# A change to a kernel

A Trainium2 kernel in raw Bass. Each change is traced through the code before it is run; then its result is given, and at the end why.

## The inputs

The reference program's inputs, by name, type and shape:

~~~text
L0_attn_x: float32 [8, 512, 256]
L0_attn_Wq: float32 [256, 256]
L0_attn_Wk: float32 [256, 256]
L0_attn_Wv: float32 [256, 256]
L0_attn_Wo: float32 [256, 256]
L0_ffn_wq_gate: int32 [704, 256]
L0_ffn_s_gate: float32 [704]
L0_ffn_wq_up: int32 [704, 256]
L0_ffn_s_up: float32 [704]
L0_ffn_wq_down: int32 [256, 704]
L0_ffn_s_down: float32 [256]
L1_attn_ln_w: float32 [256]
L1_attn_ln_b: float32 [256]
L1_attn_W_in: float32 [256, 1288]
L1_attn_dt_bias: float32 [8]
L1_attn_A_log: float32 [8]
L1_attn_D: float32 [8]
L1_attn_norm_w: float32 [512]
L1_attn_W_out: float32 [512, 256]
L1_attn_fc1_w: float32 [256, 1024]
L1_attn_fc1_b: float32 [1024]
L1_attn_fc2_w: float32 [1024, 256]
L1_attn_fc2_b: float32 [256]
L1_ffn_gate_w: float32 [704, 256]
L1_ffn_up_w: float32 [704, 256]
L1_ffn_down_w: float32 [256, 704]
L1_ffn_gate_s: float32 [704]
L1_ffn_up_s: float32 [704]
L1_ffn_down_s: float32 [256]
~~~

## The kernel

This version passes the check below. Parts that the changes do not touch are left out, as marked.

~~~python
from contextlib import ExitStack
import numpy as np
import concourse.bass as bass
from concourse import mybir
ALU = mybir.AluOpType
ACT = mybir.ActivationFunctionType
F32 = mybir.dt.float32
F16 = mybir.dt.float16
I32 = mybir.dt.int32
P = 128
NB, S, D = 8, 512, 256
KD = D // P
NT = S // P
HID = 704
NPAIR = HID // P
NMIX = NPAIR
NUP = 2 * NPAIR + 1
HALF = P // 2
DI, DXB, NH, HD = 512, 128, 8, 64
NG = 2
GH = NH // NG
INTER = 1024
KI = DI // P
KF = INTER // P
CZ, CX, CDT, CC = 0, DI, DI + 2 * DXB, DI + 2 * DXB + NH
NSMALL = 2 * DXB + NH
WIN = CC + DI
EPS = 1e-5
WS = 64.0
ZERO_POINT = 128.0
DECAY_FLOOR = -110.0
MASKED = -30000.0
SSM_DENOM = float(D) ** 0.5 / S
def at(b, per, k):
    return b * per + k
def plan(names, first):
    count, uses = [0] * 4, {}
    for i, name in enumerate(names):
        uses[name] = (first + i % 4, count[i % 4])
        count[i % 4] += 1
    return uses, {first + j: count[j] for j in range(4)}
X_USES = ([f"{w}{m}" for m in range(KD) for w in "kvq"] + [f"o{i}" for i in range(NT // 2)]
          + [f"tr{m}" for m in range(KD)] + [f"up{t}" for t in range(NUP)] + [f"dn{i}" for i in range(NT // 2)]
          + [f"hs{m}" for m in range(KD)])
SCHED = [("X", "split"), ("Z", "down"), ("X", "qkv"), ("Y", "proj"), ("Y", "gate"), ("X", "out"), ("Y", "decays"),
         ("Y", "seg", 0), ("Y", "seg", 1), ("X", "tr"), ("Y", "seg", 2), ("Y", "seg", 3), ("Y", "fc1"), ("Y", "fc2"),
         ("Y", "pairs", 0), ("X", "up", 0, 4), ("Y", "chunk", 0), ("Y", "pairs", 1), ("X", "up", 4, 6),
         ("Y", "turned", 0), ("Y", "chunk", 1), ("Y", "pairs", 2), ("X", "up", 6, 8), ("Y", "turned", 1),
         ("Y", "chunk", 2), ("Y", "pairs", 3), ("X", "up", 8, 9), ("Y", "turned", 2), ("Y", "chunk", 3),
         ("X", "up", 9, 11), ("Y", "turned", 3), ("Y", "out"), ("X", "down", 0), ("X", "down", 1), ("Y", "tr"),
         ("X", "hat"), ("Y", "up", 0, 11), ("X", "tr2")]
WEIGHT_TURN = {("Y", "proj"): ["up0"], ("Y", "seg", 0): ["dn0"], ("Y", "fc1"): ["win"], ("Y", "pairs", 1): ["fc1"],
               ("Y", "pairs", 2): ["wout"], ("Y", "pairs", 3): ["fc2"], ("Y", "out"): ["up1"], ("Y", "up", 0, 11): ["dn1"]}
Y_PARTS = {"down": lambda: [f"dn{i}" for i in range(NT // 2)],
# ... lines 55 to 61 left out
Y_USES = []
for ch, kind, *arg in [s for s in SCHED if s[0] == "Y"] + [s for s in SCHED if s[0] == "Z"]:
    Y_USES += Y_PARTS[kind](*arg)
XU, XN = plan(X_USES, 0)
YU, YN = plan(Y_USES, 4)
USES = {"X": (XU, XN), "Y": (YU, YN)}
WEIGHTS = [
# ... lines 69 to 72 left out
WIDX = {w[0]: i for i, w in enumerate(WEIGHTS)}
WIDE = ("up0", "win", "up1")
STAGE = max(k * c for n, k, c, _, _ in WEIGHTS if n in WIDE)
def same_stage_before(i):
    users = [j for j in range(i) if (WEIGHTS[j][0] in WIDE) == (WEIGHTS[i][0] in WIDE)]
    return users[-1] + 1 if users else 0
COLS = {"lnw": KD, "lnb": KD, "fc1b": KF, "normw": KI, "sup0": NUP, "sup1": NUP}
ROWS = {"dtb": NH, "alog": NH, "dskip": NH, "sdn0": D, "sdn1": D, "fc2b": D}
def build(nc, ins, out):
    with ExitStack() as ctx:
        def sb(name, shape, dt=F32):
            return ctx.enter_context(nc.sbuf_tensor(name, shape, dt))
        def sem(name):
            return ctx.enter_context(nc.semaphore(name))
        bank = [ctx.enter_context(nc.psum_tensor(f"bank{i}", [P, 512], F32)) for i in range(8)]
# ... lines 88 to 90 left out
        decay = sb("decay", [P, (NT + 1) * NH * P])
        def stage(n, k, c):
            return decay[:, 0:k * c] if n in WIDE else decay[:, STAGE:STAGE + k * c]
        col = {n: sb(f"c_{n}", [P, c]) for n, c in COLS.items()}
        row = {n: sb(f"r_{n}", [P, c]) for n, c in ROWS.items()}
        ident = sb("ident", [P, P])
        allone = sb("allone", [P, P])
        upto = sb("upto", [P, P])
        after = sb("after", [P, P])
        negid = sb("negid", [P, P], F16)
        past = sb("past", [P, GH, P], F16)
        spare = sb("spare", [P, 1])
        half = sb("half", [P, NT])
        eps, ws2_di, ws2_eps = sb("eps", [P, NT]), sb("ws2_di", [P, NT]), sb("ws2_eps", [P, NT])
        zero_point = sb("zero_point", [P, 1])
        normws = sb("normws", [P, KI])
# ... lines 107 to 115 left out
        hsh, hsl = sb("hsh", [P, KD, S], F16), sb("hsl", [P, KD, S], F16)
# ... lines 117 to 121 left out
        dtz = sb("dtz", [P, NT * NH])
        dta, dte, dtu, dtl, dtd, dtq = (sb(n, [P, NT * NH]) for n in ("dta", "dte", "dtu", "dtl", "dtd", "dtq"))
        dt = sb("dt", [P, NT, NH])
        aexp = sb("aexp", [P, NT, NH])
        decs = sb("decs", [P, 3, NT, NH])
        E = decay[:, 0:NT * NH * P].rearrange("p (c h t) -> p c h t", c=NT, h=NH)
        R = decay[:, NT * NH * P:(NT + 1) * NH * P].rearrange("p (h t) -> p h t", h=NH)
        xdt = sb("xdt", [P, 2, NH, HD])
        xw = sb("xw", [P, NH, HD])
        st = sb("st", [P, NG, GH, HD])
        yy = sb("yy", [P, 2, DI])
        sq = sb("sq", [P, DI], F16)
        ss = sb("ss", [P, NT])
# ... lines 135 to 138 left out
        F = {}
# ... lines 140 to 148 left out
        hat = F["X"]["xa"]
# ... lines 150 to 152 left out
        w_hi, w_lo = sem("w_hi"), sem("w_lo")
        consts, masks, aneg_done, normws_done, zp_done = (
            sem(n) for n in ("consts", "masks", "aneg_done", "normws_done", "zp_done"))
        xt_in, xn_in, stored = sem("xt_in"), sem("xn_in"), sem("stored")
        xh_done, xl_done, k_done, kv_done, cum_done, vh_done, vhh_done, vhl_done = (
            sem(n) for n in ("xh_done", "xl_done", "k_done", "kv_done", "cum_done", "vh_done", "vhh_done", "vhl_done"))
        C = {ch: {n: sem(f"{n}_{ch}") for n in (
            "part", "r", "stats", "mv", "ve", "rs", "xa", "th", "tl", "sg", "h", "hh", "hl")} for ch in "XY"}
        (rx2_done, vx_done, vxe_done, vy_done, hsc_done, twice_done, hat_done, x2_done, x2b_done, hs_done, hsh_done,
         hsl_done, bT_done, cT_done, xbn_done, dtz_done, z_done, absz_done, e_done, u_done, l_done, dt_step, dt_done,
         dta_done, a_done, decs_done, R_done, E_done, W_done, xdt_done, xw_done, st_step, st_done, dx_done, yi_done,
         yb_done, y_done, yg_done, ss_done, rms_step, rms_done, ygh_done, ygl_done, gl_done, glh_done, gll_done,
         m_done, yhalf_done, yout_done) = (sem(n) for n in (
             "rx2_done vx_done vxe_done vy_done hsc_done twice_done hat_done x2_done x2b_done hs_done hsh_done "
             "hsl_done bT_done cT_done xbn_done dtz_done z_done absz_done e_done u_done l_done dt_step dt_done "
             "dta_done a_done decs_done R_done E_done W_done xdt_done xw_done st_step st_done dx_done yi_done "
             "yb_done y_done yg_done ss_done rms_step rms_done ygh_done ygl_done gl_done glh_done gll_done "
             "m_done yhalf_done yout_done").split())
        RN = {"X": NT, "Y": NT}
        release = {"X": {}, "Y": {}}
        for m in range(KD):
            release["X"].update({f"k{m}": (k_done, KD, m + 1), f"v{m}": (kv_done, KD, m + 1),
# ... lines 175 to 198 left out
        def wait_before(eng, signal, b, per, k):
            if not isinstance(b, int) or b:
                eng.wait_ge(signal, at(b, per, k - per))
        def filled(eng, ch, name, b):
            k, n = USES[ch][0][name]
            eng.wait_ge(full[k], at(b, USES[ch][1][k], n + 1))
            return bank[k]
        def use(ch, name):
            return USES[ch][0][name][0]
        def per_engine(eng, phases):
            def turn(bx, by, bz):
                for step in SCHED:
                    ch, kind, *arg = step
                    b = {"X": bx, "Y": by, "Z": bz}[ch]
                    if b is not None and (ch, kind) in phases:
                        phases[ch, kind](b, *arg)
                    if isinstance(bx, int) and bx == 0 and "weight" in phases:
                        for name in WEIGHT_TURN.get(step, []):
                            phases["weight"](name)
            turn(0, None, None)
            turn(1, 0, None)
            with eng.Fori(2, NB) as i:
                turn(i, i - 1, i - 2)
            turn(None, NB - 1, NB - 2)
            turn(None, None, NB - 1)
        block = ctx.enter_context(nc.Block())
        @block.sync
        def _(sp):
            def load_x(b):
                wait_before(sp, xl_done, b, 1, 1)
                sp.dma_start(xt[:], ins["xt"][bass.ds(b, 1)].rearrange("o (k p) s -> (o p) k s", p=P)).then_inc(xt_in, 16)
                wait_before(sp, C["X"]["r"], b, RN["X"], NT // 2)
                sp.dma_start(xn[:], ins["x"][bass.ds(b, 1)].rearrange("o (i p) d -> (o p) i d", p=P)).then_inc(xn_in, 16)
            def store(b):
                sp.wait_ge(yout_done, b + 1)
                sp.dma_start(out[bass.ds(b, 1)].rearrange("o (i p) d -> (o p) i d", p=P), yout[:]).then_inc(stored, 16)
            load_x(0)
            for i, (n, k, c, integer, _) in enumerate(WEIGHTS):
                if same_stage_before(i):
                    sp.wait_ge(w_lo, same_stage_before(i))
                dst = stage(n, k, c)
                sp.dma_start(dst.bitcast(I32) if integer else dst, ins[n]).then_inc(w_in[n not in WIDE], 16)
                if n == "up0":
                    for m in COLS:
                        sp.dma_start(col[m][:], ins[m]).then_inc(rows_in, 16)
                    for m in ROWS:
                        sp.dma_start(row[m][:], ins[m].partition_broadcast(P)).then_inc(rows_in, 16)
                if n == "win":
                    load_x(1)
            load_x(2)
            with sp.Fori(3, NB) as b:
                load_x(b)
                store(b - 3)
            for b in range(NB - 3, NB):
                store(b)
            sp.wait_ge(stored, 16 * NB + 1)
        @block.tensor
        def _(pe):
            def fill(ch, name, b):
                k, n = USES[ch][0][name]
                before = [u for u in USES[ch][0] if USES[ch][0][u] == (k, (n - 1) % USES[ch][1][k])][0]
                signal, per, which = release[ch][before]
                if n:
                    pe.wait_ge(signal, at(b, per, which))
                else:
                    wait_before(pe, signal, b, per, which)
                return bank[k]
            def three(dst, lh, ll, rh, rl, first=True, last=True, shared=False):
                nc.tensor.matmul(dst, lh, rh, start=first, stop=False, skip_group_check=shared)
                nc.tensor.matmul(dst, lh, rl, start=False, stop=False, skip_group_check=shared)
                return nc.tensor.matmul(dst, ll, rh, start=False, stop=last, skip_group_check=shared)
            def product(dst, lh, ll, rh, rl, tiles):
                for n, k in enumerate(tiles):
                    last = three(dst, lh(k), ll(k), rh(k), rl(k), n == 0, n == len(tiles) - 1)
                return last
            def chan_tile(dst, w, c0, act_h, act_l, m=P):
                return product(dst, lambda k: hi[w][:, k, c0:c0 + m], lambda k: lo[w][:, k, c0:c0 + m],
                               lambda k: act_h[:, k, :], lambda k: act_l[:, k, :], range(KD))
            def tok_tile(dst, i, act_h, act_l, w, c0, n, tiles):
                return product(dst, lambda k: act_h[:, k, i * P:(i + 1) * P], lambda k: act_l[:, k, i * P:(i + 1) * P],
                               lambda k: hi[w][:, k, c0:c0 + n], lambda k: lo[w][:, k, c0:c0 + n], tiles)
            def transposes(ch, b, names, src):
                for m in range(KD):
                    dst = fill(ch, names[m], b)
                    for i in range(NT):
                        last = nc.tensor.transpose(dst[:, i * P:(i + 1) * P], src[:, i, m * P:(m + 1) * P], ident[:])
                    last.then_inc(full[use(ch, names[m])], 1)
# ... lines 286 to 300 left out
            def attn_out(b):
                if isinstance(b, int) and b == 0:
                    pe.wait_ge(w_lo, WIDX["wo"] + 1)
                for i in range(NT // 2):
                    dst = fill("X", f"o{i}", b)
                    rows_of_two(dst, i, vhh, vhl, "wo", KD, lambda k: pe.wait_ge(vhl_done, at(b, KD, k + 1))
                                ).then_inc(full[use("X", f"o{i}")], 1)
            def x_tr(b):
                pe.wait_ge(C["X"]["xa"], at(b, 1, 1))
                transposes("X", b, ["tr0", "tr1"], F["X"]["xa"])
            def up(ch, w):
                def go(b, a, e):
                    if isinstance(b, int) and b == 0:
                        pe.wait_ge(w_lo, WIDX[w] + 1)
                    pe.wait_ge(C[ch]["tl"], at(b, KD, KD))
                    for t in range(a, e):
                        dst = fill(ch, f"up{t}", b)
                        chan_tile(dst[:], w, t * P, F[ch]["th"], F[ch]["tl"]).then_inc(full[use(ch, f"up{t}")], 1)
                return go
            def down(ch, w, b, i):
                if isinstance(b, int) and b == 0:
                    pe.wait_ge(w_lo, WIDX[w] + 1)
                dst = fill(ch, f"dn{i}", b)
                rows_of_two(dst, i, F[ch]["hh"], F[ch]["hl"], w, NPAIR + 1,
                            lambda k: pe.wait_ge(C[ch]["hl"], at(b, NPAIR + 1, k + 1))).then_inc(
                    full[use(ch, f"dn{i}")], 1)
            def x_down(b, i):
                down("X", "dn0", b, i)
            def z_down(b):
                for i in range(NT // 2):
                    down("Y", "dn1", b, i)
            def x_tr2(b):
                pe.wait_ge(hat_done, at(b, 1, 1))
                transposes("X", b, ["hs0", "hs1"], hat)
            def proj(b):
                if isinstance(b, int) and b == 0:
                    pe.wait_ge(w_lo, len(WEIGHTS))
                pe.wait_ge(hsl_done, at(b, KD, KD))
                dst = fill("Y", "bt", b)
                chan_tile(dst[:], "win", CX + DXB, hsh, hsl).then_inc(full[use("Y", "bt")], 1)
                for j in range(GH):
                    dst = fill("Y", f"ct{j}", b)
                    chan_tile(dst[:], "win", CC + j * P, hsh, hsl).then_inc(full[use("Y", f"ct{j}")], 1)
                for i in range(NT):
                    dst = fill("Y", f"sm{i}", b)
                    tok_tile(dst[:, 0:NSMALL], i, hsh, hsl, "win", CX, NSMALL, range(KD)).then_inc(
                        full[use("Y", f"sm{i}")], 1)
            def decays(b):
                dst = fill("Y", "cum", b)
                pe.wait_ge(a_done, at(b, 1, 1))
                av = aexp[:].rearrange("p c h -> p (c h)")
                nc.tensor.matmul(dst[:, 0:NT * NH], upto[:], av, start=True, stop=True)
                nc.tensor.matmul(dst[:, NT * NH:2 * NT * NH], allone[:], av, start=True, stop=True)
                nc.tensor.matmul(dst[:, 2 * NT * NH:3 * NT * NH], after[:], av, start=True, stop=True).then_inc(
                    full[use("Y", "cum")], 1)
            def gate(b):
                for i in range(NT):
                    dst = fill("Y", f"z{i}", b)
                    tok_tile(dst[:], i, hsh, hsl, "win", CZ, DI, range(KD)).then_inc(full[use("Y", f"z{i}")], 1)
            def seg(b, c):
                for g in range(NG):
                    dst = fill("Y", f"seg{c}_{g}", b)
                    if g == 0:
                        pe.wait_ge(R_done, at(b, NT, c + 1))
                    nc.tensor.matmul(dst[:], after[:], R[:, g * GH:(g + 1) * GH, :], start=True, stop=False)
                    nc.tensor.matmul(dst[:], negid[:], past[:], start=False, stop=True).then_inc(
                        full[use("Y", f"seg{c}_{g}")], 1)
            def pairs(b, c):
                tok_part = slice(c * P, (c + 1) * P)
                for g in range(NG):
                    dst = fill("Y", f"g{c}_{g}", b)
                    if g == 0:
                        pe.wait_ge(cT_done, at(b, GH, GH))
                        pe.wait_ge(bT_done, at(b, 1, 1))
                    part = slice(g * HD, (g + 1) * HD)
                    nc.tensor.matmul(dst[:], bT[part, tok_part], cT[part, :, tok_part], start=True, stop=True).then_inc(
                        full[use("Y", f"g{c}_{g}")], 1)
            def chunk(b, c):
                tok_part = slice(c * P, (c + 1) * P)
                dst = fill("Y", f"yi{c}", b)
                pe.wait_ge(xdt_done, at(b, NT, c + 1))
                pe.wait_ge(W_done, at(b, NT * NG, (c + 1) * NG))
                for h in range(NH):
                    last = nc.tensor.matmul(dst[:, h * HD:(h + 1) * HD], E[:, c, h, :], xdt[:, c % 2, h, :],
                                            start=True, stop=True)
                last.then_inc(full[use("Y", f"yi{c}")], 1)
                if c < NT - 1:
                    dst = fill("Y", f"ds{c}", b)
                    pe.wait_ge(xw_done, at(b, NT - 1, c + 1))
                    pe.wait_ge(xbn_done, at(b, NT, c + 1))
                    nc.tensor.matmul(dst[:], xbn[:, c, DXB:2 * DXB], xw[:].rearrange("p h d -> p (h d)"),
                                     start=True, stop=True).then_inc(full[use("Y", f"ds{c}")], 1)
                if c:
                    dst = fill("Y", f"yx{c}", b)
                    pe.wait_ge(st_done, at(b, NT - 1, c))
                    d4 = dst[:].rearrange("p (g j d) -> p g j d", g=NG, j=GH)
                    for j in range(GH):
                        last = nc.tensor.matmul(d4[:, :, j, :], cT[:, j, tok_part], st[:, :, j, :],
                                                start=True, stop=True)
                    last.then_inc(full[use("Y", f"yx{c}")], 1)
            def turned(b, c):
                dst = fill("Y", f"ty{c}", b)
                pe.wait_ge(yg_done, at(b, NT, c + 1))
                for k in range(KI):
                    last = nc.tensor.transpose(dst[:, k * P:(k + 1) * P], yy[:, c % 2, k * P:(k + 1) * P], ident[:])
                last.then_inc(full[use("Y", f"ty{c}")], 1)
            def fc1(b):
                for t in range(KF):
                    dst = fill("Y", f"f{t}", b)
                    chan_tile(dst[:], "fc1", t * P, hsh, hsl).then_inc(full[use("Y", f"f{t}")], 1)
            def fc2(b):
                for i in range(NT // 2):
                    dst = fill("Y", f"m{i}", b)
                    rows_of_two(dst, i, glh, gll, "fc2", KF, lambda k: pe.wait_ge(gll_done, at(b, KF, k + 1))
                                ).then_inc(full[use("Y", f"m{i}")], 1)
            def y_out(b):
                for i in range(NT):
                    dst = fill("Y", f"o{i // 2}", b) if i % 2 == 0 else dst
                    pe.wait_ge(ygl_done, at(b, NT, i + 1))
                    last = tok_tile(dst[:, i % 2 * D:(i % 2 + 1) * D], i, ygh, ygl, "wout", 0, D, range(KI))
                    if i % 2:
                        last.then_inc(full[use("Y", f"o{i // 2}")], 1)
            def y_tr(b):
                pe.wait_ge(C["Y"]["xa"], at(b, 1, 1))
                transposes("Y", b, ["tq0", "tq1"], F["Y"]["xa"])
            pe.wait_ge(masks, 5)
            pe.wait_ge(w_lo, WIDX["wqkv"] + 1)
            per_engine(pe, {
                ("X", "qkv"): qkv, ("X", "out"): attn_out, ("X", "tr"): x_tr, ("X", "up"): up("X", "up0"),
                ("X", "down"): x_down, ("X", "tr2"): x_tr2, ("Y", "proj"): proj, ("Y", "gate"): gate,
                ("Y", "decays"): decays, ("Y", "seg"): seg, ("Y", "pairs"): pairs, ("Y", "chunk"): chunk,
                ("Y", "turned"): turned, ("Y", "fc1"): fc1, ("Y", "fc2"): fc2, ("Y", "out"): y_out,
                ("Y", "tr"): y_tr, ("Y", "up"): up("Y", "up1"), ("Z", "down"): z_down})
        @block.scalar
        def _(act):
            def weight(name):
                i = WIDX[name]
                n, k, c, integer, scale = WEIGHTS[i]
                act.wait_ge(w_in[n not in WIDE], 16 * sum((w[0] in WIDE) == (n in WIDE) for w in WEIGHTS[:i + 1]))
                src, dst = stage(n, k, c), hi[n][:].rearrange("p k c -> p (k c)")
                if n == "wout":
# ... lines 442 to 450 left out
                last.then_inc(w_hi, 1)
            def split(b):
                act.wait_ge(xt_in, at(b, 16, 16))
                nc.scalar.copy(xh[:], xt[:]).then_inc(xh_done, 1)
            def qkv(b):
                for m in range(KD):
                    src = filled(act, "X", f"k{m}", b)
# ... lines 458 to 461 left out
            def split_tr(ch, names):
                def go(b):
                    for m in range(KD):
                        src = filled(act, ch, names[m], b)
                        nc.scalar.copy(F[ch]["th"][:, m, :], src[:]).then_inc(C[ch]["th"], 1)
                return go
            def up(ch, scales):
                def go(b, a, e):
                    f = F[ch]
                    for t in range(a, e):
                        p0, p1 = (0, P) if t < 2 * NPAIR else (HALF, P)
                        pair = t // 2 if t < 2 * NPAIR else NPAIR
                        if t % 2 == 0:
                            src = filled(act, ch, f"up{t}", b)
                            if pair:
                                act.wait_ge(C[ch]["h"], at(b, NPAIR + 1, pair))
                            if t < 2 * NPAIR:
                                nc.scalar.activation(f["sg"][:], src[:], ACT.Silu,
                                                     scale=col[scales][:, t:t + 1]).then_inc(C[ch]["sg"], 1)
                            else:
                                nc.scalar.activation(f["sg"][HALF:P, :], src[0:HALF, :], ACT.Silu,
                                                     scale=col[scales][0:HALF, t:t + 1]).then_inc(C[ch]["sg"], 1)
                        if t % 2 or t == 2 * NPAIR:
                            act.wait_ge(C[ch]["h"], at(b, NPAIR + 1, pair + 1))
                            nc.scalar.copy(f["hh"][p0:P, pair, :], f["h32"][p0:P, pair % 2, :]).then_inc(C[ch]["hh"], 1)
                return go
            def x_tr2(b):
                for m in range(KD):
                    src = filled(act, "X", f"hs{m}", b)
                    nc.scalar.activation(hs32[:, m, :], src[:], ACT.Identity, bias=col["lnb"][:, m:m + 1],
                                         scale=col["lnw"][:, m:m + 1]).then_inc(hs_done, 1)
            def proj(b):
                src = filled(act, "Y", "bt", b)
                nc.scalar.activation(bT[:], src[:], ACT.Copy, scale=1 / WS).then_inc(bT_done, 1)
                for j in range(GH):
                    src = filled(act, "Y", f"ct{j}", b)
                    nc.scalar.activation(cT[:, j, :], src[:], ACT.Copy, scale=1 / WS).then_inc(cT_done, 1)
                for i in range(NT):
                    src = filled(act, "Y", f"sm{i}", b)
                    nc.scalar.activation(xbn[:, i, :], src[:, 0:2 * DXB], ACT.Copy, scale=1 / WS).then_inc(xbn_done, 1)
                act.preload_act_table_set("natural_log_exp_and_others")
                act.wait_ge(absz_done, at(b, 1, 1))
                nc.scalar.activation(dte[:], dta[:], ACT.Exp, scale=-1.0).then_inc(e_done, 1)
                act.wait_ge(u_done, at(b, 1, 1))
                nc.scalar.activation(dtl[:], dtu[:], ACT.Ln).then_inc(l_done, 1)
            def decays(b):
                src = filled(act, "Y", "cum", b)
                nc.scalar.activation(decs[:].rearrange("p w c h -> p (w c h)"), src[:, 0:3 * NT * NH], ACT.Exp).then_inc(
                    decs_done, 1)
            def gate(b):
                for i in range(NT):
                    src = filled(act, "Y", f"z{i}", b)
                    nc.scalar.activation(zs[:, i, :], src[:], ACT.Silu, scale=1 / WS).then_inc(z_done, 1)
            def seg(b, c):
                for g in range(NG):
                    src = filled(act, "Y", f"seg{c}_{g}", b)
                    nc.scalar.activation(E[:, c, g * GH:(g + 1) * GH, :].rearrange("p h t -> p (h t)"), src[:],
                                         ACT.Exp).then_inc(E_done, 1)
# ... lines 520 to 546 left out
        def _(dve):
# ... lines 548 to 571 left out
            def low(out, src, high):
                return v.tensor_tensor(out, src, high, ALU.subtract)
# ... lines 574 to 589 left out
            def split(b):
                dve.wait_ge(xh_done, at(b, 1, 1))
                low(xl[:], xt[:], xh[:]).then_inc(xl_done, 1)
# ... lines 593 to 618 left out
            def split_tr(ch, names):
                def go(b):
                    for m in range(KD):
                        dve.wait_ge(C[ch]["th"], at(b, KD, m + 1))
                        low(F[ch]["tl"][:, m, :], bank[use(ch, names[m])][:], F[ch]["th"][:, m, :]).then_inc(
                            C[ch]["tl"], 1)
                return go
            def up(ch, scales):
                def go(b, a, e):
                    f = F[ch]
                    for t in range(a, e):
                        if t % 2 == 0 and t < 2 * NPAIR:
                            continue
                        pair = t // 2
                        p0 = 0 if t < 2 * NPAIR else HALF
                        src = filled(dve, ch, f"up{t}", b)
                        dve.wait_ge(C[ch]["sg"], at(b, NPAIR + 1, pair + 1))
                        if pair >= 2:
                            dve.wait_ge(C[ch]["hl"], at(b, NPAIR + 1, pair - 1))
                        v.scalar_tensor_tensor(out=f["h32"][p0:P, pair % 2, :], in0=src[p0:P, :],
                                               scalar=col[scales][p0:P, t:t + 1], in1=f["sg"][p0:P, :],
                                               op0=ALU.mult, op1=ALU.mult).then_inc(C[ch]["h"], 1)
                return go
# ... lines 642 to 650 left out
            def x_down(b, i):
                down("X", "sdn0", b, i)
                if i:
                    norm_stats("X", b, 1)
# ... lines 655 to 661 left out
            def x_hat(b):
                dve.wait_ge(hsc_done, at(b, 1, 1))
                normed("X", hat, hsc, hat_done)
                dve.wait_ge(twice_done, at(b, 1, 1))
                normed("X", x2, twice, x2_done)
# ... lines 667 to 672 left out
            def proj(b):
                for i in range(NT):
                    src = filled(dve, "Y", f"sm{i}", b)
                    dve.wait_ge(xbn_done, at(b, NT, i + 1))
                    v.scalar_tensor_tensor(out=dtz[:, i * NH:(i + 1) * NH], in0=src[:, 2 * DXB:NSMALL], scalar=1 / WS,
                                           in1=row["dtb"][:], op0=ALU.mult, op1=ALU.add).then_inc(dtz_done, 1)
                dve.wait_ge(dtz_done, at(b, NT, NT))
                v.scalar_tensor_tensor(out=dta[:], in0=dtz[:], scalar=-1.0, in1=dtz[:], op0=ALU.mult,
                                       op1=ALU.max).then_inc(absz_done, 1)
                dve.wait_ge(e_done, at(b, 1, 1))
                v.tensor_scalar(dtu[:], dte[:], 1.0, None, ALU.add).then_inc(u_done, 1)
                dve.wait_ge(u_done, at(b, 1, 1))
                v.tensor_scalar(dtd[:], dtu[:], -1.0, None, ALU.add).then_inc(dt_step, 1)
                dve.wait_ge(dt_step, at(b, 9, 1))
                v.tensor_scalar(dtq[:], dtd[:], -0.5, 1.0, ALU.mult, ALU.add).then_inc(dt_step, 1)
                dve.wait_ge(dt_step, at(b, 9, 2))
                v.tensor_tensor(dtq[:], dtq[:], dtd[:], ALU.mult).then_inc(dt_step, 1)
                dve.wait_ge(dt_step, at(b, 9, 3))
                dve.wait_ge(l_done, at(b, 1, 1))
                v.tensor_tensor(dtq[:], dtq[:], dtl[:], ALU.max).then_inc(dt_step, 1)
                dve.wait_ge(dt_step, at(b, 9, 4))
                v.tensor_tensor(dtq[:], dtq[:], dtd[:], ALU.min).then_inc(dt_step, 1)
                dve.wait_ge(dt_step, at(b, 9, 5))
                v.tensor_scalar(dtd[:], dtd[:], 1e-30, None, ALU.add).then_inc(dt_step, 1)
                dve.wait_ge(dt_step, at(b, 9, 6))
                v.reciprocal(dtd[:], dtd[:]).then_inc(dt_step, 1)
                dve.wait_ge(dt_step, at(b, 9, 7))
                v.scalar_tensor_tensor(out=dtq[:], in0=dtq[:], scalar=1e-30, in1=dtd[:], op0=ALU.add,
                                       op1=ALU.mult).then_inc(dt_step, 1)
                dve.wait_ge(dt_step, at(b, 9, 8))
                v.tensor_tensor(dtq[:], dtq[:], dte[:], ALU.mult).then_inc(dt_step, 1)
                dve.wait_ge(dt_step, at(b, 9, 9))
                v.scalar_tensor_tensor(out=dt[:].rearrange("p c h -> p (c h)"), in0=dtz[:], scalar=0.0, in1=dtq[:],
                                       op0=ALU.max, op1=ALU.add).then_inc(dt_done, 1)
                dve.wait_ge(dt_done, at(b, 1, 1))
                v.tensor_tensor(dta[:].rearrange("p (c h) -> p c h", c=NT), dt[:],
                                aneg[:].unsqueeze(1).to_broadcast([P, NT, NH]), ALU.mult).then_inc(dta_done, 1)
                dve.wait_ge(dta_done, at(b, 1, 1))
                v.tensor_scalar(aexp[:].rearrange("p c h -> p (c h)"), dta[:], DECAY_FLOOR, None, ALU.max).then_inc(
                    a_done, 1)
            def pairs(b, c):
                for g in range(NG):
                    src = filled(dve, "Y", f"g{c}_{g}", b)
                    dve.wait_ge(E_done, at(b, NT * NG, c * NG + g + 1))
                    w = E[:, c, g * GH:(g + 1) * GH, :].rearrange("p h t -> p (h t)")
                    v.tensor_tensor(w, src[:], w, ALU.mult).then_inc(W_done, 1)
            def chunk(b, c):
                if c < NT - 1:
                    dve.wait_ge(decs_done, at(b, 1, 1))
                    src = filled(dve, "Y", f"ds{c}", b)
                    for g in range(NG):
                        part = slice(g * HD, (g + 1) * HD)
                        own = src[part, g * GH * HD:(g + 1) * GH * HD].rearrange("p (j d) -> p j d", j=GH)
                        if c == 0:
                            last = v.tensor_copy(st[part, g, :, :], own)
                        else:
                            filled(dve, "Y", f"yx{c}", b)
                            dve.wait_ge(st_done, at(b, NT - 1, c))
                            v.tensor_tensor(st[part, g, :, :], st[part, g, :, :],
                                            decs[part, 1, c, g * GH:(g + 1) * GH].unsqueeze(2).to_broadcast([HD, GH, HD]),
                                            ALU.mult).then_inc(st_step, 1)
                            dve.wait_ge(st_step, at(b, (NT - 2) * NG, (c - 1) * NG + g + 1))
                            last = v.tensor_tensor(st[part, g, :, :], st[part, g, :, :], own, ALU.add)
                    last.then_inc(st_done, 1)
                y = yy[:, c % 2, :]
                src = filled(dve, "Y", f"yi{c}", b)
                dve.wait_ge(dx_done, at(b, NT, c + 1))
                v.tensor_tensor(y, src[:], y, ALU.add).then_inc(yi_done, 1)
                if c:
                    src = filled(dve, "Y", f"yx{c}", b)
                    s3 = src[:].rearrange("p (h d) -> p h d", h=NH)
                    v.tensor_tensor(s3, s3, decs[:, 0, c, :].unsqueeze(2).to_broadcast([P, NH, HD]),
                                    ALU.mult).then_inc(yb_done, 1)
                    dve.wait_ge(yb_done, at(b, NT - 1, c))
                    dve.wait_ge(yi_done, at(b, NT, c + 1))
                    v.tensor_tensor(y, src[:], y, ALU.add).then_inc(y_done, 1)
                    dve.wait_ge(y_done, at(b, NT - 1, c))
                dve.wait_ge(yi_done, at(b, NT, c + 1))
                dve.wait_ge(z_done, at(b, NT, c + 1))
                v.tensor_tensor(y, y, zs[:, c, :], ALU.mult).then_inc(yg_done, 1)
            def turned(b, c):
                dve.wait_ge(ygh_done, at(b, NT, c + 1))
                tok_part = slice(c * P, (c + 1) * P)
                low(ygl[:, :, tok_part], bank[use("Y", f"ty{c}")][:].rearrange("p (k t) -> p k t", k=KI),
                    ygh[:, :, tok_part]).then_inc(ygl_done, 1)
            def fc1(b):
                for t in range(KF):
                    dve.wait_ge(gl_done, at(b, KF, t + 1))
                    v.tensor_copy(glh[:, t, :], gl32[:, t % 2, :]).then_inc(glh_done, 1)
            def fc2(b):
                dve.wait_ge(x2b_done, at(b, 1, 1))
                for i in range(NT // 2):
# ... lines 765 to 783 left out
            weight("wo")
            dve.wait_ge(rows_in, 16 * (len(COLS) + len(ROWS)))
            v.tensor_scalar(normws[:], col["normw"][:], WS, None, ALU.mult).then_inc(normws_done, 1)
            dve.wait_ge(aneg_done, 1)
            v.tensor_scalar(aneg[:], aneg[:], -1.0, None, ALU.mult).then_inc(aneg_done, 1)
            per_engine(dve, {
                "weight": weight, ("X", "split"): lambda b: None if isinstance(b, int) and b == 0 else split(b),
                ("X", "qkv"): qkv, ("X", "out"): attn_out, ("X", "tr"): split_tr("X", ["tr0", "tr1"]),
                ("X", "up"): up("X", "sup0"), ("X", "down"): x_down, ("X", "hat"): x_hat, ("X", "tr2"): x_tr2,
                ("Y", "proj"): proj, ("Y", "pairs"): pairs, ("Y", "chunk"): chunk, ("Y", "turned"): turned,
                ("Y", "fc1"): fc1, ("Y", "fc2"): fc2, ("Y", "out"): y_out, ("Y", "tr"): split_tr("Y", ["tq0", "tq1"]),
                ("Y", "up"): up("Y", "sup1"), ("Z", "down"): z_down})
        @block.gpsimd
        def _(pool):
            g = nc.gpsimd
            for tile, value in ((ident, 0.0), (upto, 1.0), (after, 1.0), (negid, 0.0), (past, 1.0)):
                g.memset(tile[:], value).then_inc(consts, 1)
            pool.wait_ge(consts, 11)
            g.affine_select(out=ident[:], in_=ident[:], pattern=[[-1, P]], compare_op=ALU.not_equal, fill=1.0, base=0,
                            channel_multiplier=1).then_inc(masks, 1)
            g.affine_select(out=upto[:], in_=upto[:], pattern=[[1, P]], compare_op=ALU.is_ge, fill=0.0, base=0,
                            channel_multiplier=-1).then_inc(masks, 1)
            g.affine_select(out=after[:], in_=after[:], pattern=[[-1, P]], compare_op=ALU.is_gt, fill=0.0, base=0,
                            channel_multiplier=1).then_inc(masks, 1)
            g.affine_select(out=negid[:], in_=negid[:], pattern=[[-1, P]], compare_op=ALU.not_equal, fill=MASKED,
                            base=0, channel_multiplier=1).then_inc(masks, 1)
            g.affine_select(out=past[:], in_=past[:], pattern=[[0, GH], [-1, P]], compare_op=ALU.is_gt, fill=0.0,
                            base=0, channel_multiplier=1).then_inc(masks, 1)
            pool.wait_ge(masks, 5)
            pool.wait_ge(rows_in, 16 * (len(COLS) + len(ROWS)))
            def inv_root(ch, b, turn):
                f, c = F[ch], C[ch]
                pool.wait_ge(c["mv"], at(b, 2, turn + 1))
                g.tensor_tensor(f["ve"][:], f["mv"][:, :, 1], eps[:], ALU.add).then_inc(c["ve"], 1)
                pool.wait_ge(c["ve"], at(b, 2, turn + 1))
                g.tensor_tensor(f["rs"][:], f["ve"][:], half[:], ALU.pow).then_inc(c["rs"], 1)
            def qkv(b):
                for m in range(KD):
                    pool.wait_ge(vhh_done, at(b, KD, m + 1))
                    g.tensor_tensor(vhl[:, m, :], vh32[:, m, :], vhh[:, m, :], ALU.subtract).then_inc(vhl_done, 1)
            def up(ch):
                def go(b, a, e):
                    f = F[ch]
                    for t in range(a, e):
                        if t % 2 == 0 and t < 2 * NPAIR:
                            continue
                        pair = t // 2
                        p0 = 0 if t < 2 * NPAIR else HALF
                        pool.wait_ge(C[ch]["hh"], at(b, NPAIR + 1, pair + 1))
                        if p0:
                            pool.wait_ge(C[ch]["hl"], at(b, NPAIR + 1, pair))
                        g.tensor_tensor(f["hl"][p0:P, pair, :], f["h32"][p0:P, pair % 2, :], f["hh"][p0:P, pair, :],
                                        ALU.subtract).then_inc(C[ch]["hl"], 1)
                        if p0:
                            pool.wait_ge(C[ch]["hl"], at(b, NPAIR + 1, pair + 1))
                return go
            def x_down(b, i):
                if i == 0:
                    return
# ... lines 843 to 854 left out
                g.tensor_tensor(hsc[:], f["rs"][:], vy[:], ALU.mult).then_inc(hsc_done, 1)
            def x_hat(b):
                pool.wait_ge(x2_done, at(b, 1, 1))
                g.tensor_tensor(x2[:], x2[:], row["fc2b"][:].unsqueeze(1).to_broadcast([P, NT, D]), ALU.add).then_inc(
                    x2b_done, 1)
            def seg(b, c):
                pool.wait_ge(a_done, at(b, 1, 1))
                if c:
                    filled(pool, "Y", f"seg{c - 1}_{NG - 1}", b)
                g.tensor_tensor(R, aexp[:, c, :].unsqueeze(2).to_broadcast([P, NH, P]),
                                upto[:].unsqueeze(1).to_broadcast([P, NH, P]), ALU.mult).then_inc(R_done, 1)
            def chunk(b, c):
                x3 = xbn[:, c, 0:DXB].rearrange("p (g o d) -> p g o d", g=NG, o=1).to_broadcast([P, NG, GH, HD])
                if c == 0:
                    pool.wait_ge(xbn_done, at(b, NT, NT))
                    pool.wait_ge(dt_done, at(b, 1, 1))
                if c >= 2:
                    filled(pool, "Y", f"yi{c - 2}", b)
                    pool.wait_ge(xw_done, at(b, NT - 1, c - 1))
                g.tensor_tensor(xdt[:, c % 2].rearrange("p (g j) d -> p g j d", g=NG), x3,
                                dt[:, c, :].rearrange("p (g j o) -> p g j o", g=NG, o=1).to_broadcast([P, NG, GH, HD]),
                                ALU.mult).then_inc(xdt_done, 1)
                if c >= 2:
                    filled(pool, "Y", f"ty{c - 2}", b)
                    pool.wait_ge(ss_done, at(b, NT, c - 1))
                g.tensor_tensor(yy[:, c % 2, :].rearrange("p (g j d) -> p g j d", g=NG, j=GH), x3,
                                row["dskip"][:].rearrange("p (g j o) -> p g j o", g=NG, o=1).to_broadcast(
                                    [P, NG, GH, HD]), ALU.mult).then_inc(dx_done, 1)
                if c < NT - 1:
                    if c:
                        filled(pool, "Y", f"ds{c - 1}", b)
                    pool.wait_ge(xdt_done, at(b, NT, c + 1))
                    pool.wait_ge(decs_done, at(b, 1, 1))
                    g.tensor_tensor(xw[:], xdt[:, c % 2], decs[:, 2, c, :].unsqueeze(2).to_broadcast([P, NH, HD]),
                                    ALU.mult).then_inc(xw_done, 1)
            def turned(b, c):
                if c < NT - 1:
                    return
# ... lines 893 to 897 left out
                g.tensor_tensor(rms[:], rms[:], half[:], ALU.pow).then_inc(rms_done, 1)
            def fc1(b):
                for t in range(KF):
                    pool.wait_ge(glh_done, at(b, KF, t + 1))
                    g.tensor_tensor(gll[:, t, :], gl32[:, t % 2, :], glh[:, t, :], ALU.subtract).then_inc(gll_done, 1)
            per_engine(pool, {
                ("X", "qkv"): qkv, ("X", "out"): lambda b: inv_root("X", b, 0), ("X", "up"): up("X"),
                ("X", "down"): x_down, ("X", "hat"): x_hat, ("Y", "seg"): seg, ("Y", "chunk"): chunk,
                ("Y", "turned"): turned, ("Y", "fc1"): fc1, ("Y", "out"): lambda b: inv_root("Y", b, 0),
                ("Y", "up"): up("Y"), ("Z", "down"): lambda b: inv_root("Y", b, 1)})
def ktiles(w):
    k, c = w.shape
    if k % P:
        w = np.concatenate([w[:k // P * P], np.zeros((P - k % P, c), w.dtype), w[k // P * P:]])
    return np.ascontiguousarray(w.reshape(-1, P, c).transpose(1, 0, 2)).reshape(P, -1)
def up_order(gate, up):
    parts = []
    for t in range(NPAIR):
        parts += [gate[t * P:(t + 1) * P], up[t * P:(t + 1) * P]]
    return np.concatenate(parts + [gate[NPAIR * P:], up[NPAIR * P:]])
def columns(v):
    return np.ascontiguousarray(v.reshape(-1, P).T)
def kernel(**inputs):
# ... lines 921 to 941 left out
    ins = {n: nc.dram_tensor(f"in_{n}", v.shape, mybir.dt.from_np(v.dtype), kind="ExternalInput").ap()
           for n, v in arrays.items()}
    out = nc.dram_tensor("out", (NB, S, D), F32, kind="ExternalOutput").ap()
# ... lines 945 to 948 left out
~~~

## The check

Each version is built for the chip and then run in the instruction-level simulator with its race detector on. The run must end, and the outputs must be finite and agree with the reference within bounds. A version can fail by a data race, a semaphore race, a deadlock, NaN or inf, wrong values, a read of memory that it has not written, or a refusal by the build. The simulator fills memory that was never written with NaN and refuses most reads of bytes that still belong to an earlier tile.

## Change 1, to the kernel above

~~~diff
--- before.py
+++ after.py
@@ -42,8 +42,8 @@
 X_USES = ([f"{w}{m}" for m in range(KD) for w in "kvq"] + [f"o{i}" for i in range(NT // 2)]
           + [f"tr{m}" for m in range(KD)] + [f"up{t}" for t in range(NUP)] + [f"dn{i}" for i in range(NT // 2)]
           + [f"hs{m}" for m in range(KD)])
-SCHED = [("X", "split"), ("Z", "down"), ("X", "qkv"), ("Y", "proj"), ("Y", "gate"), ("X", "out"), ("Y", "decays"),
-         ("Y", "seg", 0), ("Y", "seg", 1), ("X", "tr"), ("Y", "seg", 2), ("Y", "seg", 3), ("Y", "fc1"), ("Y", "fc2"),
+SCHED = [("X", "split"), ("Z", "down"), ("Y", "gate"), ("Y", "proj"), ("X", "qkv"), ("Y", "decays"), ("Y", "seg", 0),
+         ("Y", "seg", 1), ("X", "out"), ("Y", "seg", 2), ("Y", "seg", 3), ("Y", "fc1"), ("X", "tr"), ("Y", "fc2"),
          ("Y", "pairs", 0), ("X", "up", 0, 4), ("Y", "chunk", 0), ("Y", "pairs", 1), ("X", "up", 4, 6),
          ("Y", "turned", 0), ("Y", "chunk", 1), ("Y", "pairs", 2), ("X", "up", 6, 8), ("Y", "turned", 1),
          ("Y", "chunk", 2), ("Y", "pairs", 3), ("X", "up", 8, 9), ("Y", "turned", 2), ("Y", "chunk", 3),
@@ -97,6 +97,7 @@
         allone = sb("allone", [P, P])
         upto = sb("upto", [P, P])
         after = sb("after", [P, P])
+        upto16, after16 = sb("upto16", [P, P], F16), sb("after16", [P, P], F16)
         negid = sb("negid", [P, P], F16)
         past = sb("past", [P, GH, P], F16)
         spare = sb("spare", [P, 1])
@@ -125,7 +126,9 @@
         aexp = sb("aexp", [P, NT, NH])
         decs = sb("decs", [P, 3, NT, NH])
         E = decay[:, 0:NT * NH * P].rearrange("p (c h t) -> p c h t", c=NT, h=NH)
-        R = decay[:, NT * NH * P:(NT + 1) * NH * P].rearrange("p (h t) -> p h t", h=NH)
+        Rh, Rl = (decay[:, (2 * NT + i) * NH * P // 2:(2 * NT + i + 1) * NH * P // 2].bitcast(F16).rearrange(
+            "p (h t) -> p h t", h=NH) for i in range(2))
+        ah, al = sb("ah", [P, NT, NH], F16), sb("al", [P, NT, NH], F16)
         xdt = sb("xdt", [P, 2, NH, HD])
         xw = sb("xw", [P, NH, HD])
         st = sb("st", [P, NG, GH, HD])
@@ -160,12 +163,12 @@
             "part", "r", "stats", "mv", "ve", "rs", "xa", "th", "tl", "sg", "h", "hh", "hl")} for ch in "XY"}
         (rx2_done, vx_done, vxe_done, vy_done, hsc_done, twice_done, hat_done, x2_done, x2b_done, hs_done, hsh_done,
          hsl_done, bT_done, cT_done, xbn_done, dtz_done, z_done, absz_done, e_done, u_done, l_done, dt_step, dt_done,
-         dta_done, a_done, decs_done, R_done, E_done, W_done, xdt_done, xw_done, st_step, st_done, dx_done, yi_done,
+         dta_done, a_done, ah_done, al_done, decs_done, Rh_done, Rl_done, E_done, W_done, xdt_done, xw_done, st_step, st_done, dx_done, yi_done,
          yb_done, y_done, yg_done, ss_done, rms_step, rms_done, ygh_done, ygl_done, gl_done, glh_done, gll_done,
          m_done, yhalf_done, yout_done) = (sem(n) for n in (
              "rx2_done vx_done vxe_done vy_done hsc_done twice_done hat_done x2_done x2b_done hs_done hsh_done "
              "hsl_done bT_done cT_done xbn_done dtz_done z_done absz_done e_done u_done l_done dt_step dt_done "
-             "dta_done a_done decs_done R_done E_done W_done xdt_done xw_done st_step st_done dx_done yi_done "
+             "dta_done a_done ah_done al_done decs_done Rh_done Rl_done E_done W_done xdt_done xw_done st_step st_done dx_done yi_done "
              "yb_done y_done yg_done ss_done rms_step rms_done ygh_done ygl_done gl_done glh_done gll_done "
              "m_done yhalf_done yout_done").split())
         RN = {"X": NT, "Y": NT}
@@ -360,9 +363,11 @@
             def seg(b, c):
                 for g in range(NG):
                     dst = fill("Y", f"seg{c}_{g}", b)
-                    if g == 0:
-                        pe.wait_ge(R_done, at(b, NT, c + 1))
-                    nc.tensor.matmul(dst[:], after[:], R[:, g * GH:(g + 1) * GH, :], start=True, stop=False)
+                    group = slice(g * GH, (g + 1) * GH)
+                    pe.wait_ge(Rh_done, at(b, NT * NG, c * NG + g + 1))
+                    nc.tensor.matmul(dst[:], after16[:], Rh[:, group, :], start=True, stop=False)
+                    pe.wait_ge(Rl_done, at(b, NT * NG, c * NG + g + 1))
+                    nc.tensor.matmul(dst[:], after16[:], Rl[:, group, :], start=False, stop=False)
                     nc.tensor.matmul(dst[:], negid[:], past[:], start=False, stop=True).then_inc(
                         full[use("Y", f"seg{c}_{g}")], 1)
             def pairs(b, c):
@@ -423,7 +428,7 @@
             def y_tr(b):
                 pe.wait_ge(C["Y"]["xa"], at(b, 1, 1))
                 transposes("Y", b, ["tq0", "tq1"], F["Y"]["xa"])
-            pe.wait_ge(masks, 5)
+            pe.wait_ge(masks, 7)
             pe.wait_ge(w_lo, WIDX["wqkv"] + 1)
             per_engine(pe, {
                 ("X", "qkv"): qkv, ("X", "out"): attn_out, ("X", "tr"): x_tr, ("X", "up"): up("X", "up0"),
@@ -710,6 +715,20 @@
                 dve.wait_ge(dta_done, at(b, 1, 1))
                 v.tensor_scalar(aexp[:].rearrange("p c h -> p (c h)"), dta[:], DECAY_FLOOR, None, ALU.max).then_inc(
                     a_done, 1)
+                dve.wait_ge(a_done, at(b, 1, 1))
+                v.tensor_copy(ah[:], aexp[:]).then_inc(ah_done, 1)
+                dve.wait_ge(ah_done, at(b, 1, 1))
+                low(al[:], aexp[:], ah[:]).then_inc(al_done, 1)
+            def seg(b, c):
+                for n in range(NG):
+                    group = slice(n * GH, (n + 1) * GH)
+                    if c:
+                        filled(dve, "Y", f"seg{c - 1}_{n}", b)
+                    else:
+                        dve.wait_ge(al_done, at(b, 1, 1))
+                        dve.wait_ge(masks, 7)
+                    v.tensor_tensor(Rl[:, group, :], al[:, c, group].unsqueeze(2).to_broadcast([P, GH, P]),
+                                    upto16[:].unsqueeze(1).to_broadcast([P, GH, P]), ALU.mult).then_inc(Rl_done, 1)
             def pairs(b, c):
                 for g in range(NG):
                     src = filled(dve, "Y", f"g{c}_{g}", b)
@@ -790,26 +809,29 @@
                 "weight": weight, ("X", "split"): lambda b: None if isinstance(b, int) and b == 0 else split(b),
                 ("X", "qkv"): qkv, ("X", "out"): attn_out, ("X", "tr"): split_tr("X", ["tr0", "tr1"]),
                 ("X", "up"): up("X", "sup0"), ("X", "down"): x_down, ("X", "hat"): x_hat, ("X", "tr2"): x_tr2,
-                ("Y", "proj"): proj, ("Y", "pairs"): pairs, ("Y", "chunk"): chunk, ("Y", "turned"): turned,
+                ("Y", "proj"): proj, ("Y", "seg"): seg, ("Y", "pairs"): pairs, ("Y", "chunk"): chunk, ("Y", "turned"): turned,
                 ("Y", "fc1"): fc1, ("Y", "fc2"): fc2, ("Y", "out"): y_out, ("Y", "tr"): split_tr("Y", ["tq0", "tq1"]),
                 ("Y", "up"): up("Y", "sup1"), ("Z", "down"): z_down})
         @block.gpsimd
         def _(pool):
             g = nc.gpsimd
-            for tile, value in ((ident, 0.0), (upto, 1.0), (after, 1.0), (negid, 0.0), (past, 1.0)):
+            for tile, value in ((ident, 0.0), (upto, 1.0), (after, 1.0), (upto16, 1.0), (after16, 1.0), (negid, 0.0),
+                                (past, 1.0)):
                 g.memset(tile[:], value).then_inc(consts, 1)
-            pool.wait_ge(consts, 11)
+            pool.wait_ge(consts, 13)
             g.affine_select(out=ident[:], in_=ident[:], pattern=[[-1, P]], compare_op=ALU.not_equal, fill=1.0, base=0,
                             channel_multiplier=1).then_inc(masks, 1)
-            g.affine_select(out=upto[:], in_=upto[:], pattern=[[1, P]], compare_op=ALU.is_ge, fill=0.0, base=0,
-                            channel_multiplier=-1).then_inc(masks, 1)
-            g.affine_select(out=after[:], in_=after[:], pattern=[[-1, P]], compare_op=ALU.is_gt, fill=0.0, base=0,
-                            channel_multiplier=1).then_inc(masks, 1)
+            for tile in (upto, upto16):
+                g.affine_select(out=tile[:], in_=tile[:], pattern=[[1, P]], compare_op=ALU.is_ge, fill=0.0, base=0,
+                                channel_multiplier=-1).then_inc(masks, 1)
+            for tile in (after, after16):
+                g.affine_select(out=tile[:], in_=tile[:], pattern=[[-1, P]], compare_op=ALU.is_gt, fill=0.0, base=0,
+                                channel_multiplier=1).then_inc(masks, 1)
             g.affine_select(out=negid[:], in_=negid[:], pattern=[[-1, P]], compare_op=ALU.not_equal, fill=MASKED,
                             base=0, channel_multiplier=1).then_inc(masks, 1)
             g.affine_select(out=past[:], in_=past[:], pattern=[[0, GH], [-1, P]], compare_op=ALU.is_gt, fill=0.0,
                             base=0, channel_multiplier=1).then_inc(masks, 1)
-            pool.wait_ge(masks, 5)
+            pool.wait_ge(masks, 7)
             pool.wait_ge(rows_in, 16 * (len(COLS) + len(ROWS)))
             def inv_root(ch, b, turn):
                 f, c = F[ch], C[ch]
@@ -858,12 +880,15 @@
                 g.tensor_tensor(x2[:], x2[:], row["fc2b"][:].unsqueeze(1).to_broadcast([P, NT, D]), ALU.add).then_inc(
                     x2b_done, 1)
             def seg(b, c):
-                pool.wait_ge(a_done, at(b, 1, 1))
-                if c:
-                    filled(pool, "Y", f"seg{c - 1}_{NG - 1}", b)
-                g.tensor_tensor(R, aexp[:, c, :].unsqueeze(2).to_broadcast([P, NH, P]),
-                                upto[:].unsqueeze(1).to_broadcast([P, NH, P]), ALU.mult).then_inc(R_done, 1)
-            def chunk(b, c):
+                for n in range(NG):
+                    group = slice(n * GH, (n + 1) * GH)
+                    if c:
+                        filled(pool, "Y", f"seg{c - 1}_{n}", b)
+                    else:
+                        pool.wait_ge(ah_done, at(b, 1, 1))
+                    g.tensor_tensor(Rh[:, group, :], ah[:, c, group].unsqueeze(2).to_broadcast([P, GH, P]),
+                                    upto16[:].unsqueeze(1).to_broadcast([P, GH, P]), ALU.mult).then_inc(Rh_done, 1)
+            def pairs(b, c):
                 x3 = xbn[:, c, 0:DXB].rearrange("p (g o d) -> p g o d", g=NG, o=1).to_broadcast([P, NG, GH, HD])
                 if c == 0:
                     pool.wait_ge(xbn_done, at(b, NT, NT))
@@ -902,7 +927,7 @@
                     g.tensor_tensor(gll[:, t, :], gl32[:, t % 2, :], glh[:, t, :], ALU.subtract).then_inc(gll_done, 1)
             per_engine(pool, {
                 ("X", "qkv"): qkv, ("X", "out"): lambda b: inv_root("X", b, 0), ("X", "up"): up("X"),
-                ("X", "down"): x_down, ("X", "hat"): x_hat, ("Y", "seg"): seg, ("Y", "chunk"): chunk,
+                ("X", "down"): x_down, ("X", "hat"): x_hat, ("Y", "seg"): seg, ("Y", "pairs"): pairs,
                 ("Y", "turned"): turned, ("Y", "fc1"): fc1, ("Y", "out"): lambda b: inv_root("Y", b, 0),
                 ("Y", "up"): up("Y"), ("Z", "down"): lambda b: inv_root("Y", b, 1)})
 def ktiles(w):
~~~

### Trace

1. Hunks in order.
- SCHED: Y gate now precedes Y proj, X qkv follows them, and X out and X tr move later. `Y_USES` is rebuilt, so Y bank slots 4 to 7 shift.
- New `upto16` and `after16`, [128,128] F16.
- R (4 KiB per partition) becomes `Rh` and `Rl`, F16 views of the tail of `decay`. New `ah`, `al`, [128,4,8] F16.
- R_done becomes Rh_done and Rl_done, with ah_done and al_done added.
- PE seg: three matmuls per group, with waits per group.
- PE start wait on masks is 7.
- DVE proj adds the ah/al split. DVE gains seg, which writes `Rl`, and its phase table gets the entry.
- Pool: 7 memsets, consts 13, 7 selects, masks 7.
- Pool seg writes `Rh` per group. Pool's chunk body moves to pairs, and its phase table follows.

2. Constants. Memsets go from 5 to 7, so consts goes from 11 to 13, leaving the same 6 increments from elsewhere. The selects are ident, upto, upto16, after, after16, negid and past: 7, which matches `wait_ge(masks, 7)`. Both F16 mask tiles are filled by a memset before their select, which `pool.wait_ge(consts, 13)` orders.

3. Views. NT*NH*P = 4096 floats. `Rh` starts at float (8+0)*1024/2 = 4096 and ends at 4608; `Rl` covers 4608 to 5120, the end of `decay`. Each has 512 floats = 1024 F16 = 8*128. They do not overlap each other or E (0 to 4095).

4. seg operands. `after16` and `Rh[:, group, :]` are F16, N = 4*128 = 512, one bank. start is True, False, False and stop comes last, so one group clears the bank's bits and then accumulates. At c=0, g=0 PE waits for 1; at c=3, g=1 for 3*2+1+1 = 8, the last increment per batch for NG*NT = 8. Pool's and DVE's counts match.

5. Does anything overwrite `Rl` while PE reads it? For c≥1 DVE calls `filled(dve, "Y", f"seg{c - 1}_{n}", b)`, incremented on that group's last matmul; PE matmuls complete in program order, so the Rl matmul is finished. For c=0, b>0, `al_done` follows DVE's sm waits in proj(b), whose PE matmuls come after seg 3 of b-1. `Rh` gets the same cover through `ah_done`.

6. ah and al. `dve.wait_ge(a_done, ...)` precedes the copy and `ah_done` precedes the subtraction. Pool's read of `ah` for c=3 must finish before the next batch's copy. DVE pairs waits E_done, which follows the seg matmul, which follows Rh_done. That closes it.

7. Pool's moved body at pairs(c). At c=2 it waits for yi0 and ty0; SCHED places chunk 0 and turned 0 before pairs 2. At c=3 it needs yi1 and ty1; turned 1 is before pairs 3. At c=1 it needs ds0, from chunk 0, before pairs 1. `decs_done` comes from the earlier decays step. No cycle shows here.

8. Moved gate. Which wait shields PE's read of `hsh` and `hsl`? PE gate is `dst = fill("Y", f"z{i}", b)` then `tok_tile(dst[:], i, hsh, hsl, "win", CZ, DI, range(KD))`. It has no wait of its own on those tiles. In the old order proj came first, with `pe.wait_ge(hsl_done, at(b, KD, KD))` and, for b=0, `pe.wait_ge(w_lo, len(WEIGHTS))`. Gate inherited both. Now proj runs after gate.

9. Trace PE for b=0. turn(0, None, None) ends with x_tr2(0): PE waits hat_done, transposes into hs0 and hs1, and increments full. turn(1, 0, None) then begins: split has no PE phase, Z down is skipped because bz is None, and gate(0) is next. Its first fill, z0, has n=0 if it is the bank's first Y use, and `wait_before` skips for integer b=0. Y's first uses are exactly the four z uses, since Y_USES follows SCHED and gate has NT=4 uses over four banks. So z0 to z3 all have n=0, and PE issues the gate matmuls with no wait at all.

10. Meanwhile who writes the operands? ACT's x_tr2 must see full for hs0, run the Identity activation into `hs32` and increment hs_done. The F16 halves `hsh` and `hsl` are derived afterwards; those lines are left out, but the hs_done, hsh_done and hsl_done names and the wait in proj show the chain. PE's last earlier wait is for `hat_done`, upstream of the transposes and hence upstream of these writes. It cannot order them before the gate reads.

11. Could a z bank's release order it in later batches? For b≥1 the fill waits for the release of the final Y use in that bank from batch b-1. For z0, those reads belong to the previous batch and do not depend on the new hsl(b). Z down(b-1) in between waits on `C["Y"]["hl"]` of the older batch. Neither covers `hsl_done` for b ahead of the z0 matmuls, so the missing edge recurs there.

12. Weight `win` at b=0: PE's last w_lo wait is for dn0. The WEIGHTS order is left out, so whether that covers `win` is undecided. The activation race does not depend on it.

13. Reverse direction: the next hsh/hsl writes happen after proj(b) and fc1(b) in PE order, and Y's later transposes carry that through full. This does not repair the missing read-after-write edge.

14. Kind of failure. At b=0 the first read likely reaches bytes not written yet, which would be NaN. But it is first of all an unordered write and read of `hsh` and `hsl` between PE and the engines that produce them, and the race detector is on. No deadlock was found, and the new F16 path is sound. The forecast ranks a data race first, with an unwritten read or NaN as the alternative label for the same missing wait.

Verdict before the run: it fails with a data race (chance of passing: 4 in 100).

### Result

The version read memory that it had not written, or went out of bounds.

~~~text
RuntimeError: Attempt to read data for sbuf tensor hsh (id: 64) accessed memory that's uninitialized
~~~

## Trying a fix

Steps 8 to 11 already hold this fault: the message's `hsh` is the operand of `tok_tile` in PE's `gate`, now ahead of `proj` and its `hsl_done` wait. A repair gives `gate` that wait, and for b=0 the `w_lo` wait that guards `win`, keeping the new SCHED.

~~~diff
--- before.py
+++ after.py
@@ -358,4 +358,7 @@
                     full[use("Y", "cum")], 1)
             def gate(b):
+                if isinstance(b, int) and b == 0:
+                    pe.wait_ge(w_lo, len(WEIGHTS))
+                pe.wait_ge(hsl_done, at(b, KD, KD))
                 for i in range(NT):
                     dst = fill("Y", f"z{i}", b)
~~~

The waits stand before the first gate matmul of each batch, so PE reads `hsh`, `hsl` and `win` only when complete. Both counts are reached in the turn before, without work from the waiting turn, so no cycle arises; the waits left in `proj` are redundant. The remaining risk is a second fault behind the first: the left-out release table, the moved X out and X tr phases, or Pool's body in `pairs`. The printed waits show no such fault. Chance of passing: 85 in 100.

The patched version passed the check.

The run confirms that the two waits at the head of `gate` are enough; the patched version was not run on a chip. The patch cures the fault: the new `SCHED` and the F16 path stay. The same waits in `proj` are now redundant and could have been moved instead. No run tested the `w_lo` wait alone, so the need for it is not proven.

## Why change 1 failed

The check refuses this matmul's read of memory that was never written; that decides the case. Before the change, `proj` ran first on PE, and `gate` inherited its ordering in program order.

A chip would be harmed too (not run). The Trainium skill's architecture overview says engines synchronize only through semaphores, so the matmul would take whatever SBUF held.

The trace in hindsight. Steps 8 to 10 reached the missing wait. The error is in step 14, which ranked "a data race first, with an unwritten read or NaN as the alternative label". An earlier sentence of the same step said that the first read at b=0 "likely reaches bytes not written yet". The ranking put the race report ahead of the memory check. Step 9 had already shown no wait in batch 0, and the chain in step 10 leaves the first `hsh` write downstream of transposes just issued. The lines that write `hsh` and `hsl` are left out, so that chain is read from the semaphore names and the wait in `proj`; the message bears out that `hsh` was still unwritten. A tile still empty at its first read pointed to the unwritten-read outcome, which the check lists separately.

Step 10 is also wrong that "PE's last earlier wait is for `hat_done`". `transposes` calls `fill`, and hs0 and hs1 are entries 23 and 24 of `X_USES`, counted from 0: bank 3 with n = 5 and bank 0 with n = 6. Each therefore waits for a release, that of up9 and of up10. Those waits are also upstream of the `hsh` writes, so the conclusion stands.

Step 11's race in later batches concerns the same missing wait. The failing run stopped before it could report one, and the patched version has the wait in every batch.

To carry over. When phases are reordered on an engine, list the waits that the formerly first phase supplied to later readers of the same tiles. If the new first reader runs unguarded in batch 0 on a tile nothing has yet filled, forecast an unwritten read ahead of a race.
